# A change to a kernel

A Trainium2 kernel in raw Bass. Each change is traced through the code before it is run; then its result is given, and at the end why.

## The inputs

From the reference program:

~~~python
kernel_name = 'mk_seq_postln_d1_jaxref_r8_c4c50a'
~~~

The reference program's inputs, by name, type and shape:

~~~text
L0_attn_x: float32 [2, 1024, 256]
L0_attn_w_aq: float32 [4, 4, 256, 128]
L0_attn_w_ak: float32 [4, 256, 128]
L0_attn_w_av: float32 [4, 256, 128]
L0_attn_w_ao: float32 [4, 4, 128, 256]
L0_ffn_gate_w: float32 [256, 64]
L0_ffn_bias: float32 [64]
L0_ffn_w_gate: float32 [64, 256, 96]
L0_ffn_w_up: float32 [64, 256, 96]
L0_ffn_w_down: float32 [64, 96, 256]
L0_ffn_ws_gate: float32 [256, 96]
L0_ffn_ws_up: float32 [256, 96]
L0_ffn_ws_down: float32 [96, 256]
~~~

## The kernel

This version passes the check below. Parts that the changes do not touch are left out, as marked.

~~~python
from contextlib import ExitStack
import numpy as np
import concourse.bass as bass
from concourse import mybir
ALU = mybir.AluOpType
ACT = mybir.ActivationFunctionType
AX_X = mybir.AxisListType.X
F32 = mybir.dt.float32
F32R = mybir.dt.float32r
BF16 = mybir.dt.bfloat16
U32 = mybir.dt.uint32
P = 128
B, T, M = 2, 1024, 256
G, H, D = 4, 4, 128
NT = T // P
TILES = B * NT
MC = M // P
HD = H * D
NEG = -1e30
EPS = 1e-5
E, K, F = 64, 6, 96
# ... lines 22 to 25 left out
WB = 8
ROUNDS = PAIRS // WB
EB = 4
FB = 4
HALF = P // 2
# ... lines 31 to 38 stand in the diff
EXPERT_LINKS = 6
RING = 3
# ... lines 41 to 47 stand in the diff
        u, j = waiting.pop(0)
# ... lines 49 to 59 stand in the diff
                product()
            yield j
    def drain(below):
        while waiting and waiting[0][0] < below:
            product()
    def misc(i, g, h):
        out = {(0, 0): [("qkt", i, 1)], (0, 1): [("proj", i, 2)], (1, 0): [("qkt", i, 2)],
               (1, 1): [("proj", i, 3)], (2, 0): [("qkt", i, 3)]}.get((g, h), [])[:]
        p, n = i - 1, i + 1
        if n < TILES:
            out += {(1, 3): [("xt", n)], (2, 1): [("proj", n, "K")]}.get((g, h), [])
            if n % NT:
                out += {(2, 3): [("qkt", n, "K"), ("proj", n, 0)], (3, 1): [("qkt", n, 0), ("proj", n, 1)],
                        (3, 2): [("proj", n, "V")]}.get((g, h), [])
        if p >= 0:
            out += {(1, 2): [("outproj", p)], (1, 3): [("norm", p)], (2, 0): [("x1t", p)], (2, 1): [("rtr", p)],
                    (2, 2): [("pick", p, 0)], (2, 3): [("ht", p), ("pick", p, 1)], (3, 0): [("sd", p), ("pick", p, 2)],
                    (3, 1): [("pick", p, 3)], (3, 2): [("pick", p, 4)], (3, 3): [("pick", p, 5)]}.get((g, h), [])
        if p >= 1:
# ... lines 79 to 88 stand in the diff
            seq += [("qkt", i, "K"), ("proj", i, 0)]
            if i:
# ... lines 91 to 110 stand in the diff
            pass
    drain(UNITS)
    p = TILES - 1
    seq += [("pick", p - 1, 6), ("pick", p - 1, 7), ("count", p - 1), ("place", p - 1)]
    seq += [(s, p) for s in ("outproj", "norm", "x1t", "rtr")] + [("pick", p, 0), ("ht", p), ("pick", p, 1), ("sd", p)]
    seq += [("pick", p, n) for n in range(2, 8)] + [("count", p), ("place", p)]
    return seq
RINGED = ("xt", "proj", "qkt", "ptrans", "linv", "outproj", "x1t", "rtr", "ht", "count", "sd")
def ring_places(seq):
    places, n = {}, 0
    for s in seq:
        if s[0] in RINGED:
# ... lines 123 to 125 left out
SEQ = schedule()
PLACE, TURNS = ring_places(SEQ)
PT_AT = {s[1:]: n for n, s in enumerate(s for s in SEQ if s[0] == "ptrans")}
PT_ALL = len(PT_AT)
PROJ_AT = {s[1:]: n for n, s in enumerate(s for s in SEQ if s[0] == "proj")}
ROPE_AT = {k: n for n, k in enumerate(k for k in PROJ_AT if k[1] != "V")}
QKT_AT = {s[1:]: n for n, s in enumerate(s for s in SEQ if s[0] == "qkt")}
assert [s[1:] for s in SEQ if s[0] == "qkt"] == list(ROPE_AT)
def build(nc, x, w_aq, w_ak, w_av, w_ao, gate_w, bias, w_gate, w_up, w_down, ws_gate, ws_up, ws_down,
          rope_cos, rope_sin, out):
    slot_rows = nc.dram_tensor("slot_rows", (E * HALF, ROW), F32, kind="Internal").ap()
    expert_rows = nc.dram_tensor("expert_rows", (TOKENS * K, M), F32, kind="Internal").ap()
    z_rows = nc.dram_tensor("z_rows", (TOKENS, M), F32, kind="Internal").ap()
    xf = x.rearrange("b t m -> (b t) m")
    of = out.rearrange("b t m -> (b t) m")
    with ExitStack() as ctx:
        def sb(name, shape, dt, where=ctx):
            return where.enter_context(nc.sbuf_tensor(name, shape, dt))
        def sem(name):
            return ctx.enter_context(nc.semaphore(name))
        ident = sb("ident", [P, P], F32)
# ... lines 147 to 160 left out
        wr_hi = sb("wr_hi", [P, MC, 256], F32R)
        wr_lo = sb("wr_lo", [P, MC, 256], F32R)
        wsd_hi = sb("wsd_hi", [F, M], F32R)
        wsd_lo = sb("wsd_lo", [F, M], F32R)
        att = ExitStack()
        w_hi = sb("w_hi", [P, 6, H, MC, D], F32R, att)
        w_lo = sb("w_lo", [P, 6, H, MC, D], F32R, att)
# ... lines 168 to 176 stand in the diff
        sin_sb = sb("sin_sb", [P, NT, D // 2], F32, att)
        x_sb = sb("x_sb", [P, XB, M], F32, att)
        xt_hi = sb("xt_hi", [P, MC, P], F32R, att)
# ... lines 180 to 193 stand in the diff
        rstd = sb("rstd", [P, 1], F32, att)
        x1t_hi = sb("x1t_hi", [P, MC, P], F32R, att)
        x1t_lo = sb("x1t_lo", [P, MC, P], F32R, att)
        sig = sb("sig", [P, E + F], F32, att)
        hid = sb("hid", [P, F], F32, att)
        ht_hi = sb("ht_hi", [F, P], F32R, att)
        ht_lo = sb("ht_lo", [F, P], F32R, att)
        z_sb = sb("z_sb", [P, M], F32, att)
# ... lines 202 to 224 left out
        exp = ExitStack()
        wgu = sb("wgu", [P, WB, 2, 2, MC, F], F32, exp)
        wdn = sb("wdn", [F, WB, 2, M], F32, exp)
        srow = sb("srow", [P, WB, ROW], F32, exp)
        sxt = sb("sxt", [P, 2, MC, P], F32, exp)
        gexp = sb("gexp", [P, F], F32, exp)
        gsig = sb("gsig", [P, F], F32, exp)
        gact = sb("gact", [P, F], F32, exp)
        hid_t = sb("hid_t", [F, 2, P], F32, exp)
        hid_e = sb("hid_e", [P, 2, F], F32, exp)
        slot_now = sb("slot_now", [P, 1], F32, exp)
        mine = sb("mine", [P, K], F32, exp)
        mine_k = sb("mine_k", [P, K], F32, exp)
        slot_w = sb("slot_w", [P, WB], F32, exp)
        which = sb("which", [P, 1], F32, exp)
        goal = sb("goal", [P, 1], F32, exp)
        goal_u = sb("goal_u", [P, EB], U32, exp)
        nmr = sb("nmr", [P, FB, 1], F32, exp)
        erow = sb("erow", [P, EB, M], F32, exp)
        yk = sb("yk", [P, FB, K, M], F32, exp)
        zf = sb("zf", [P, FB, M], F32, exp)
        ysum = sb("ysum", [P, FB, M], F32, exp)
        fstats = sb("fstats", [P, 6], F32, exp)
        fmv = sb("fmv", [P, FB, 2], F32, exp)
        fve = sb("fve", [P, FB, 1], F32, exp)
        frs = sb("frs", [P, FB, 1], F32, exp)
        fout = sb("fout", [P, FB, M], F32, exp)
        exp.close()
        s_ps = ctx.enter_context(nc.psum_tensor("s_ps", [P, 2, T], F32))
        o_ps = ctx.enter_context(nc.psum_tensor("o_ps", [P, 512], F32))
        ring = ctx.enter_context(nc.psum_tensor("ring", [P, RING, 512], F32))
# ... lines 256 to 263 left out
        whi_ready = sem("whi_ready")
        wlo_ready = sem("wlo_ready")
        wlo_pool_ready = sem("wlo_pool_ready")
# ... lines 267 to 276 left out
        x_loaded = [sem(f"x_loaded{n}") for n in range(XB)]
# ... lines 278 to 280 left out
        proj_ready = sem("proj_ready")
        rot_ready = sem("rot_ready")
        qkt_ready = sem("qkt_ready")
        qk_hi_ready = sem("qk_hi_ready")
        scores_ready = sem("scores_ready")
# ... lines 286 to 291 stand in the diff
        o_ready = sem("o_ready")
        attn_ready = sem("attn_ready")
        var_ready = sem("var_ready")
        rstd_ready = sem("rstd_ready")
# ... lines 296 to 307 left out
        scattered = [sem(f"scattered{n}") for n in range(2)]
# ... lines 309 to 325 left out
        nmr_ready = sem("nmr_ready")
        half_ready = sem("half_ready")
        fout_ready = sem("fout_ready")
        fin_own = sem("fin_own")
# ... lines 330 to 349 stand in the diff
            eng.wait_ge(ring_read[r], turn + 1)
        def reader(ins, step):
            ins.then_inc(ring_read[PLACE[step][0]], 1)
        def bank(step):
            return ring[:, PLACE[step][0], :]
# ... lines 355 to 358 left out
        def _(sp):
            def load_x(i):
                sp.dma_start(x_sb[:, i % XB, :], xf[i * P:(i + 1) * P, :]).then_inc(x_loaded[i % XB], 16)
            load_x(0)
# ... lines 363 to 369 stand in the diff
                    sp.dma_start(sin_sb[:, :, :], rope_sin.rearrange("(n p) d -> p n d", p=P)).then_inc(table_loaded, 16)
            sp.dma_start(raw_r[:, :, 0:E], gate_w.rearrange("(p c) e -> p c e", c=MC)).then_inc(wr_loaded, 16)
            sp.dma_start(raw_r[:, :, E:E + F], ws_gate.rearrange("(p c) e -> p c e", c=MC)).then_inc(wr_loaded, 16)
# ... lines 373 to 378 stand in the diff
            sp.dma_start(slot_rows.rearrange("(p n) r -> p n r", p=P),
                         blank[:, :].rearrange("p (a r) -> p a r", a=1).to_broadcast([P, E * HALF // P, ROW])
                         ).then_inc(blank_stored, 16)
            def blank_experts(i):
                sp.dma_start(expert_rows[i * P * K:(i + 1) * P * K, :].rearrange("(p n) m -> p n m", p=P),
                             blank[:, 0:M].rearrange("p (a r) -> p a r", a=1).to_broadcast([P, K, M])
                             ).then_inc(experts_blank, 16)
            for s in SEQ:
                if s[0] == "xt" and 1 <= s[1] < TILES - 1:
                    i = s[1] + 1
                    if i >= XB:
                        sp.wait_ge(var_ready, i - XB + 1)
                    load_x(i)
                if s[0] == "proj" and s[2] == 3:
                    sp.wait_ge(proj_ready, PROJ_AT[s[1:]] + 1)
                    blank_experts(s[1])
                if s[0] == "sd":
                    i = s[1]
                    read(sp, s)
                    sp.dma_start(z_rows[i * P:(i + 1) * P, :], z_sb[:, :]).then_inc(z_stored, 16)
            sp.wait_ge(z_stored, 16 * TILES)
            sp.wait_ge(proj_ready, len(PROJ_AT))
            def load_pair(n, k):
                for a, w in enumerate((w_gate, w_up)):
                    sp.dma_start(wgu[:, k, :, a, :, :].rearrange("p e c f -> p e (c f)"),
                                 w[bass.ds(2 * n, 2), :, :].rearrange("e (p c) f -> p e (c f)", c=MC)
                                 ).then_inc(experts_loaded[k], 16)
                sp.dma_start(wdn[:, k, :, :], w_down[bass.ds(2 * n, 2), :, :].rearrange("e f m -> f e m")
                             ).then_inc(experts_loaded[k], 16)
            def load_slots(n, k):
                sp.dma_start(srow[:, k, :], slot_rows[bass.ds(n * P, P), :]).then_inc(srow_loaded[k], 16)
            for k in range(WB):
                load_pair(k, k)
            sp.wait_ge(attention_left, 1)
            for n in range(2):
                sp.wait_ge(scattered[n], 8 * K * TILES)
            for k in range(WB):
                load_slots(k, k)
            with sp.Fori(1, PAIRS // WB) as r:
                for k in range(WB):
                    sp.wait_ge(dn_ready, at(r, WB, k + 1 - WB))
                    load_slots(r * WB + k, k)
                    load_pair(r * WB + k, k)
            for n in range(EB):
                sp.wait_ge(erow_sent[n], 16 * (PAIRS // EB))
            def sums(t, k):
                used(sp, fvar_ready, t - FB + 1)
                sp.dma_start(yk[:, k, :, :], expert_rows[bass.ds(t * P * K, P * K), :].rearrange(
                    "(p k) m -> p k m", k=K)).then_inc(yk_loaded[k], 16)
                sp.dma_start(zf[:, k, :], z_rows[bass.ds(t * P, P), :]).then_inc(zf_loaded[k], 16)
            def store(t, k):
                sp.wait_ge(fout_ready, t + 1)
                sp.dma_start(of[bass.ds(t * P, P), :], fout[:, k, :]).then_inc(out_stored[k], 16)
            for k in range(FB):
                sums(k, k)
            with sp.Fori(1, TILES // FB) as r:
# ... lines 435 to 437 left out
            for k in range(FB):
                store(TILES - FB + k, k)
            for k in range(FB):
                sp.wait_ge(out_stored[k], 16 * (TILES // FB))
        @block.gpsimd
        def _(pool):
            own = [0]
            def link(ins):
                own[0] += 1
                ins.then_inc(pool_own, 1)
# ... lines 448 to 450 left out
            link(pool.memset(ident[:, :], 0.0))
            link(pool.affine_select(out=ident[:, :], in_=ident[:, :], compare_op=ALU.not_equal, fill=1.0, base=0,
                                    pattern=[[-1, P]], channel_multiplier=1))
            link(pool.tensor_copy(ident_bf[:, :], ident[:, :]))
# ... lines 455 to 463 left out
            link(pool.memset(row[:, :, :], 0.0))
            link(pool.iota(iota_e[:, :], pattern=[[1, E]], base=0, channel_multiplier=0,
                           allow_small_or_imprecise_dtypes=True))
            link(pool.iota(choice_far[:, :], pattern=[[1, K]], base=-int(FAR), channel_multiplier=0,
                           allow_small_or_imprecise_dtypes=True))
            pool.iota(token[:, :], pattern=[[0, 1]], base=-P, channel_multiplier=1,
# ... lines 470 to 488 stand in the diff
                    pool.tensor_tensor(rstd[:, :], var_eps[:, :], minus_half[:, :], ALU.pow).then_inc(rstd_ready, 1)
                if s[0] == "place":
                    i = s[1]
                    if i == 0:
                        pool.wait_ge(blank_stored, 16)
                    pool.wait_ge(placed, i + 1)
                    for k in range(K):
                        pool.indirect_dma_start(
                            slot_rows[:, :], bass.IndirectOffsetOnAxis(ap=slot_u[:, i % 2, k:k + 1], axis=0),
                            row[:, i % 2, :], None, bounds_check=E * HALF - 1, oob_is_err=False
                        ).then_inc(scattered[i % 2], 16)
# ... lines 500 to 510 left out
            pool.wait_ge(experts_blank, 16 * TILES)
# ... lines 512 to 514 left out
            def half(r, k):
                pool.wait_ge(yk_loaded[k], at(r, 16, 16))
                pool.tensor_tensor(yk[:, k, 0:3, :], yk[:, k, 0:3, :], yk[:, k, 3:6, :], ALU.add).then_inc(half_ready, 1)
# ... lines 518 to 520 left out
            with pool.Fori(0, TILES // FB) as r:
# ... lines 522 to 525 left out
                deviation(r, FB - 1)
        @block.scalar
        def _(act):
            def split(hi, raw):
# ... lines 530 to 536 stand in the diff
            split(wsd_hi[:, :], raw_d).then_inc(wmisc_hi_ready, 1)
            act.wait_ge(wmisc_lo_ready, 2)
            for s in SEQ:
                kind = s[0]
                if kind == "xt":
                    act.wait_ge(xt_ready, s[1] + 1)
                    if s[1] >= 1:
                        act.wait_ge(proj_ready, 6 * s[1])
                    split(xt_hi[:, :, :], bank(s)[:, 0:MC * P].rearrange("p (c t) -> p c t", c=MC)
                          ).then_inc(xt_hi_ready, 1)
                if kind == "proj" and s[2] == "V":
# ... lines 548 to 554 stand in the diff
                    if name == "K":
                        if i == NT:
                            act.wait_ge(scores_ready, HEADS // B)
                        c = i % NT * P
                        dst, src = kt_hi[:, :, c:c + P], bank(s).rearrange("p (g t) -> p g t", g=G)
                    else:
                        u = i * G + name
                        dst, src = qt_hi[:, u % 2, :], bank(s)
                        if u >= 2:
# ... lines 564 to 577 stand in the diff
                                   accum_out=row_sum[:, u % 2, h:h + 1]).then_inc(probs_ready, 1)
                if kind == "ptrans":
                    n = PT_AT[s[1:]]
# ... lines 581 to 593 stand in the diff
                        act.wait_ge(rtr_ready, s[1])
                    split(x1t_hi[:, :, :], bank(s)[:, 0:MC * P].rearrange("p (c t) -> p c t", c=MC)
                          ).then_inc(x1t_hi_ready, 1)
                if kind == "rtr":
# ... lines 598 to 600 left out
                    act.activation(sig[:, :], bank(s)[:, 0:E + F], ACT.Exp, scale=-1.0).then_inc(exp_ready, 1)
                if kind == "ht":
# ... lines 603 to 605 left out
                    split(ht_hi[:, :], bank(s)[0:F, 0:P]).then_inc(ht_hi_ready, 1)
            act.wait_ge(attention_left, 1)
            def slots_in(n, k):
                act.wait_ge(st_ready, n + 1)
                used(act, gu_ready, n - 1)
                act.activation(sxt[:, k % 2, :, :], s_ps[:, k % 2, 0:MC * P].rearrange("p (c s) -> p c s", c=MC),
                               ACT.Copy).then_inc(sxt_ready, 1)
            def gate_exp(n, k):
                act.wait_ge(gu_ready, n + 1)
                used(act, hid_e_ready, n)
                act.activation(gexp[:, :], s_ps[:, k % 2, 512:512 + F], ACT.Exp, scale=-1.0
                               ).then_inc(gexp_ready, 1)
            def hidden_in(r, k):
# ... lines 619 to 621 left out
                act.activation(hid_t[:, k % 2, :], ring[0:F, 2, 0:P], ACT.Copy).then_inc(hid_t_ready, 1)
            def rows_out(r, k):
# ... lines 624 to 626 left out
                act.activation(erow[:, k % EB, :], ring[:, k % 2, 0:M], ACT.Copy, scale=slot_w[:, k:k + 1]
# ... lines 628 to 654 left out
            with act.Fori(1, TILES // FB) as r:
# ... lines 656 to 658 left out
        def _(pe):
# ... lines 660 to 664 left out
            for s in SEQ:
# ... lines 666 to 668 left out
                if kind == "xt":
                    i = s[1]
                    pe.wait_ge(x_loaded[i % XB], 16 * (i // XB + 1))
                    xc = x_sb[:, i % XB, :].rearrange("t (p c) -> t c p", c=MC)
                    for c in range(MC):
                        ins = pe.transpose(bank(s)[:, c * P:(c + 1) * P], xc[:, c, :], ident[:, :])
                    ins.then_inc(xt_ready, 1)
                if kind == "proj":
# ... lines 677 to 679 left out
                    pe.wait_ge(whi_ready, n + 1)
                    if n < 4:
                        pe.wait_ge(wlo_ready, n + 1)
                    else:
                        pe.wait_ge(wlo_pool_ready, n - 3)
                    for c in range(MC):
                        for xp, wp in PASSES:
                            ins = pe.matmul(bank(s), (xt_hi, xt_lo)[xp][:, c, :], (w_hi, w_lo)[wp][:, n, :, c, :],
                                            start=(c == 0 and xp == wp == 0), stop=(c == MC - 1 and xp == 1))
                    ins.then_inc(proj_ready, 1)
                if kind == "qkt":
# ... lines 691 to 708 stand in the diff
                        e = min(a + 512, width)
                        last = e == width
                        for qp, kp in PASSES:
                            pe.matmul(s_ps[:, n % 2, c + a:c + e], q[qp], k[kp][:, a:e],
                                      start=(qp == kp == 0), stop=(qp == 1 and not last))
                        if last:
                            ins = pe.matmul(s_ps[:, n % 2, c + e - P:c + e], ident_bf[:, :], causal_bf[:, :],
                                            start=False, stop=True)
# ... lines 717 to 748 stand in the diff
                    ins.then_inc(attn_ready, 1)
                if kind == "x1t":
                    i = s[1]
                    pe.wait_ge(x1_ready, i + 1)
                    xc = row[:, i % 2, 0:M].rearrange("t (p c) -> t c p", c=MC)
                    for c in range(MC):
                        ins = pe.transpose(bank(s)[:, c * P:(c + 1) * P], xc[:, c, :], ident[:, :])
                    ins.then_inc(x1t_ready, 1)
                if kind == "rtr":
                    read(pe, ("x1t", s[1]))
                    pe.wait_ge(wmisc_lo_ready, 2)
                    for c in range(MC):
                        for xp, wp in PASSES:
                            ins = pe.matmul(bank(s)[:, 0:E + 2 * F], (x1t_hi, x1t_lo)[xp][:, c, :],
                                            (wr_hi, wr_lo)[wp][:, c, :],
                                            start=(c == 0 and xp == wp == 0), stop=(c == MC - 1 and xp == 1))
                    ins.then_inc(rtr_ready, 1)
                if kind == "ht":
                    read(pe, ("rtr", s[1]))
                    pe.transpose(bank(s)[0:F, 0:P], hid[:, :], ident[:, :]).then_inc(ht_ready, 1)
                if kind == "count":
                    pe.wait_ge(chose_ready, s[1] + 1)
                    pe.matmul(bank(s)[:, 0:E], before_bf[:, :], chose[:, :], start=True, stop=False)
                    pe.matmul(bank(s)[:, 0:E], ones_bf[:, :], taken[:, :], start=False, stop=True
                              ).then_inc(count_ready, 1)
                if kind == "sd":
                    read(pe, ("ht", s[1]))
                    for n, (hp, wp) in enumerate(PASSES):
                        ins = pe.matmul(bank(s)[:, 0:M], (ht_hi, ht_lo)[hp][:, :], (wsd_hi, wsd_lo)[wp][:, :],
                                        start=(n == 0), stop=(n == 2))
                    ins.then_inc(sd_ready, 1)
            pe.wait_ge(attention_left, 1)
            def slots_t(r, k):
# ... lines 782 to 784 left out
                xc = srow[:, k, 0:M].rearrange("t (p c) -> t c p", c=MC)
                for c in range(MC):
                    ins = pe.transpose(s_ps[:, k % 2, c * P:(c + 1) * P], xc[:, c, :], ident[:, :])
                ins.then_inc(st_ready, 1)
            def gate_up(r, k):
# ... lines 790 to 793 left out
                for e in range(2):
                    half = slice(e * HALF, (e + 1) * HALF)
                    for c in range(MC):
                        ins = pe.matmul(s_ps[half, k % 2, 512:512 + 2 * F], sxt[:, k % 2, c, half],
                                        wgu[:, k, e, :, c, :], start=(c == 0), stop=(c == MC - 1))
                ins.then_inc(gu_ready, 1)
            def hidden_t(r, k):
# ... lines 801 to 803 left out
                pe.transpose(ring[0:F, 2, 0:P], hid_e[:, k % 2, :], ident[:, :]).then_inc(htr_ready, 1)
            def down(r, k):
# ... lines 806 to 808 left out
                for e in range(2):
                    half = slice(e * HALF, (e + 1) * HALF)
                    ins = pe.matmul(ring[half, k % 2, 0:M], hid_t[:, k % 2, half], wdn[:, k, e, :],
                                    start=True, stop=True)
                ins.then_inc(dn_ready, 1)
# ... lines 814 to 829 left out
            down(ROUNDS - 1, WB - 1)
        @block.vector
        def _(dve):
            def low(lo, raw, hi):
# ... lines 834 to 840 stand in the diff
            dve.wait_ge(bias_loaded, 16)
            dve.wait_ge(const_ready, 2)
            dve.wait_ge(table_loaded, 32)
            links = [0]
            def later(ins):
                links[0] += 1
                ins.then_inc(dve_own, 1)
            def settled():
                dve.wait_ge(dve_own, links[0])
            def after(ins):
                later(ins)
                settled()
# ... lines 853 to 858 left out
            for s in SEQ:
                kind = s[0]
                if kind == "xt":
                    dve.wait_ge(xt_hi_ready, s[1] + 1)
                    reader(low(xt_lo[:, :, :], bank(s)[:, 0:MC * P].rearrange("p (c t) -> p c t", c=MC),
                               xt_hi[:, :, :]), s)
                if kind == "proj" and s[2] != "V":
# ... lines 866 to 872 stand in the diff
                    reader(dve.tensor_tensor(q_sin[:, :, :, :].rearrange("p h a d -> p (h a) d"), src,
                                             wide(sin_sb[:, i % NT, :], 2 * H), ALU.mult), s)
                if kind == "qkt":
                    i, name = s[1:]
                    dve.wait_ge(qk_hi_ready, QKT_AT[s[1:]] + 1)
                    if name == "K":
                        kt_cols = slice(i % NT * P, (i % NT + 1) * P)
                        reader(low(kt_lo[:, :, kt_cols], bank(s).rearrange("p (g t) -> p g t", g=G),
                                   kt_hi[:, :, kt_cols]), s)
# ... lines 882 to 921 stand in the diff
                if kind == "x1t":
                    dve.wait_ge(x1t_hi_ready, s[1] + 1)
                    reader(low(x1t_lo[:, :, :], bank(s)[:, 0:MC * P].rearrange("p (c t) -> p c t", c=MC),
                               x1t_hi[:, :, :]), s)
                if kind == "rtr":
# ... lines 927 to 929 left out
                    after(dve.tensor_scalar(sig[:, :], sig[:, :], 1.0, None, ALU.add))
                    after(dve.reciprocal(sig[:, :], sig[:, :]))
                    after(dve.tensor_tensor(hid[:, :], bank(s)[:, E:E + F], sig[:, E:], ALU.mult))
                    reader(dve.tensor_tensor(hid[:, :], bank(s)[:, E + F:E + 2 * F], hid[:, :], ALU.mult), s)
                if kind == "pick":
                    i, part = s[1:]
                    settled()
                if kind == "pick" and part == 0:
                    after(dve.tensor_tensor(biased[:, :], sig[:, 0:E], bias_sb[:, :], ALU.add))
# ... lines 939 to 941 left out
                if kind == "pick" and part == 1:
                    after(dve.tensor_tensor(group[:, :], top2[:, :, 0], top2[:, :, 1], ALU.add))
                    later(dve.max(group_top[:, :], group[:, :]))
                if kind == "pick" and part == 2:
                    after(dve.max_index(group_at[:, :], group_top[:, :], group[:, :]))
                    later(dve.tensor_copy(group_atf[:, :], group_at[:, :]))
                if kind == "pick" and part == 3:
                    after(dve.tensor_tensor(kept4[:, :, :], each(iota_e[:, 0:EG], KG),
                                            wide(group_atf[:, 0:KG], EG), ALU.is_equal))
                    later(dve.tensor_reduce(kept[:, :], kept4[:, :, :], AX_X, ALU.add))
                if kind == "pick" and part == 4:
                    dve.tensor_tensor(open_[:, :].rearrange("p (g e) -> p g e", g=EG),
                                      biased[:, :].rearrange("p (g e) -> p g e", g=EG),
                                      each(kept[:, :], E // EG), ALU.mult)
                    after(dve.tensor_scalar(barred[:, :], kept[:, :], 1.0, -NEG, ALU.subtract, ALU.mult))
                    later(dve.tensor_tensor(open_[:, :].rearrange("p (g e) -> p g e", g=EG),
                                            open_[:, :].rearrange("p (g e) -> p g e", g=EG),
                                            each(barred[:, :], E // EG), ALU.add))
                if kind == "pick" and part == 5:
                    after(dve.max(top8[:, :], open_[:, :]))
                    after(dve.max_index(top_at[:, :], top8[:, :], open_[:, :]))
                    later(dve.tensor_copy(top_atf[:, :], top_at[:, :]))
                if kind == "pick" and part == 6:
                    after(dve.tensor_tensor(onehot[:, :, :], wide(iota_e[:, :], K),
# ... lines 966 to 971 left out
                if kind == "pick" and part == 7:
                    after(dve.tensor_tensor(onehot_s[:, :, :], onehot[:, :, :], wide(sig[:, 0:E], K), ALU.mult))
                    dve.tensor_reduce(top_s[:, :], onehot_s[:, :, :], AX_X, ALU.add).then_inc(picked, 1)
# ... lines 975 to 991 left out
                if kind == "place":
# ... lines 993 to 1001 left out
                    dve.tensor_copy(slot_u[:, i % 2, :], row[:, i % 2, S_AT:S_AT + K]).then_inc(placed, 1)
            dve.wait_ge(placed, TILES)
# ... lines 1004 to 1006 left out
            def after2(r, ins):
                links[0] += 1
                ins.then_inc(dve_own2, 1)
# ... lines 1010 to 1012 left out
            def expert_round(r):
                links[0] = 0
                for k in range(WB):
# ... lines 1016 to 1026 left out
                    place = after2(r, dve.scalar_tensor_tensor(mine_k[:, :], srow[:, k, S_AT:S_AT + K],
# ... lines 1028 to 1042 left out
                    dve.tensor_tensor(hid_e[:, k % 2, :], gate_up[:, F:], gsig[:, :], ALU.mult).then_inc(hid_e_ready, 1)
# ... lines 1044 to 1047 left out
            def add(r, ins):
                links[0] += 1
                ins.then_inc(fin_own, 1)
                dve.wait_ge(fin_own, at(r, SUM_LINKS * FB, links[0]))
            def add_up(r, k):
# ... lines 1053 to 1062 left out
                dve.tensor_scalar(fve[:, k, :], fmv[:, k, 1:2], EPS, None, ALU.add).then_inc(fvar_ready, 1)
# ... lines 1064 to 1086 left out
def kernel(**inputs):
# ... lines 1088 to 1093 left out
    for name, a in [(n, np.ascontiguousarray(inputs[n])) for n in _INS] + [("rope_cos", cos), ("rope_sin", sin)]:
        arrays[f"in_{name}_dram"] = a
        args.append(nc.dram_tensor(f"in_{name}_dram", a.shape, _mybir.dt.from_np(a.dtype), kind="ExternalInput").ap())
    args.append(nc.dram_tensor("out_0_dram", (B, T, M), F32, kind="ExternalOutput").ap())
# ... lines 1098 to 1100 left out
~~~

## The check

Each version is built for the chip and then run in the instruction-level simulator with its race detector on. The run must end, and the outputs must be finite and agree with the reference within bounds. A version can fail by a data race, a semaphore race, a deadlock, NaN or inf, wrong values, a read of memory that it has not written, or a refusal by the build. The simulator fills memory that was never written with NaN and refuses most reads of bytes that still belong to an earlier tile. The race detector takes semaphore waits and drains, with what follows from them, as order. Queue order serves between TensorE's matmuls and transposes, except in the row-tile case below; on another engine it does not order a compute instruction's write after an earlier compute instruction's read, whatever the distance. It also counts as data races, when nothing orders them, two engines on one PSUM bank and 32-partition quadrant, reads included; two matmuls from different row tiles of one tiling mode into one bank and quadrant; and two Pool instructions in which different Q7 cores both read or both write the same 16 partitions, the cores being counted from each operand's start partition. A wait on an engine's compute instruction covers its earlier compute instructions. Most reads of SBUF or PSUM bytes last written under another tensor's name are refused, padding included.

## Change 1, to the kernel above

~~~diff
--- before.py
+++ after.py
@@ -31,8 +31,9 @@
 TOKENS = B * T
 W_AT, S_AT, T_AT, ROW = M, M + K, M + 2 * K, M + 16
 FAR = 1.0e5
-UNITS = TILES * G
-HEADS = UNITS * H
+U = 2
+UNITS = TILES * G * H // U
+HEADS = UNITS * U
 PTB = 3
 LAG = 2
 SUM_LINKS = 4
@@ -41,7 +42,11 @@
 XB = 3
 BLOCKS = ["K", "V", 0, 1, 2, 3]
 def blocks(u):
-    return u // G % NT + 1
+    return u * U // (G * H) % NT + 1
+def steps(u):
+    return (blocks(u) + 1) // 2
+def keys(u, j):
+    return range(2 * j, min(2 * j + 2, blocks(u)))
 def schedule():
     seq, waiting = [], []
     def product():
@@ -49,11 +54,11 @@
         if j == 0:
             seq.append(("linv", u))
         seq.append(("pv", u, j))
-        if j == blocks(u) - 1:
+        if j == steps(u) - 1:
             seq.append(("omul", u))
     def lagging(n):
-        u, h = divmod(n, H)
-        for j in range(-(-h * blocks(u) // H), -(-(h + 1) * blocks(u) // H)):
+        u, h = divmod(n, U)
+        for j in range(-(-h * steps(u) // U), -(-(h + 1) * steps(u) // U)):
             seq.append(("ptrans", u, j))
             waiting.append((u, j))
             if len(waiting) > LAG:
@@ -79,10 +84,9 @@
             out += {(0, 0): [("pick", p - 1, 6)], (0, 1): [("pick", p - 1, 7)], (0, 2): [("count", p - 1)],
                     (0, 3): [("place", p - 1)]}.get((g, h), [])
         return out
-    late = H + 1
+    late = U + 1
     for n in range(HEADS):
-        u, h = divmod(n, H)
-        i, g = divmod(u, G)
+        i, g, h = n // (G * H), n // H % G, n % H
         if n % (NT * G * H) == 0:
             if i == 0:
                 seq += [("xt", 0), ("proj", 0, "K")]
@@ -91,20 +95,20 @@
                 for m in range(n - late, n):
                     for _ in lagging(m):
                         pass
-                drain(u)
+                drain(n // U)
             seq += [("qkt", i, 0), ("proj", i, 1), ("proj", i, "V")]
-        seq.append(("score", u, h))
+        seq.append(("score", n))
         before = n - late
         first = True
         if before >= 0 and before // (NT * G * H) == n // (NT * G * H):
             for _ in lagging(before):
                 if first:
-                    seq.append(("exp", u, h))
+                    seq.append(("exp", n))
                 first = False
         if first:
-            seq.append(("exp", u, h))
+            seq.append(("exp", n))
         if (g, h) == (1, 2):
-            drain(i * G)
+            drain(i * G * H // U)
         seq += misc(i, g, h)
     for m in range(HEADS - late, HEADS):
         for _ in lagging(m):
@@ -168,9 +172,11 @@
         wo = sb("wo", [P, G * H, M], F32, att)
         kt_hi = sb("kt_hi", [P, G, T], F32R, att)
         kt_lo = sb("kt_lo", [P, G, T], F32R, att)
-        v_sb = sb("v_sb", [P, NT, G * D], F32, att)
-        probs = sb("probs", [P, 2, H, T], F32, att)
-        pt = sb("pt", [P, PTB, HD], F32, att)
+        v_hi = sb("v_hi", [P, NT, G * D], F32R, att)
+        v_lo = sb("v_lo", [P, NT, G * D], F32R, att)
+        probs = sb("probs", [P, 2, U, T], F32, att)
+        pt_hi = sb("pt_hi", [P, PTB, 2 * U * P], F32R, att)
+        pt_lo = sb("pt_lo", [P, PTB, 2 * U * P], F32R, att)
         qt_hi = sb("qt_hi", [P, 2, HD], F32R, att)
         qt_lo = sb("qt_lo", [P, 2, HD], F32R, att)
         cos_sb = sb("cos_sb", [P, NT, D // 2], F32, att)
@@ -180,14 +186,12 @@
         xt_lo = sb("xt_lo", [P, MC, P], F32R, att)
         q_cos = sb("q_cos", [P, H, 2, D // 2], F32, att)
         q_sin = sb("q_sin", [P, H, 2, D // 2], F32, att)
-        q_rot = sb("q_rot", [P, H, 2, D // 2], F32, att)
         neg_max = sb("neg_max", [P, 8], F32, att)
-        row_sum = sb("row_sum", [P, 2, H], F32, att)
-        inv_sum = sb("inv_sum", [P, 2, H], F32, att)
-        inv_row = sb("inv_row", [P, HD], F32, att)
+        row_sum = sb("row_sum", [P, 2, U], F32, att)
+        inv_sum = sb("inv_sum", [P, 2, U], F32, att)
+        inv_row = sb("inv_row", [P, U * P], F32, att)
         ot = sb("ot", [P, G, HD], F32, att)
         row = sb("row", [P, 2, ROW], F32, att)
-        y_sb = sb("y_sb", [P, M], F32, att)
         stats = sb("stats", [P, 6], F32, att)
         mean_var = sb("mean_var", [P, 2], F32, att)
         var_eps = sb("var_eps", [P, 1], F32, att)
@@ -286,6 +290,8 @@
         max_ready = sem("max_ready")
         probs_ready = sem("probs_ready")
         ptrans_ready = sem("ptrans_ready")
+        pt_hi_ready = sem("pt_hi_ready")
+        v_hi_ready = sem("v_hi_ready")
         pv_done = sem("pv_done")
         inv_ready = sem("inv_ready")
         linv_ready = sem("linv_ready")
@@ -330,20 +336,23 @@
         out_stored = [sem(f"out_stored{n}") for n in range(FB)]
         block = ctx.enter_context(nc.Block())
         def score_cols(n):
-            few = blocks(n // H) <= 4
+            few = blocks(n // U) <= 4
             start = 512 * (n // 2 % 2) if few else 0
-            return slice(start, start + blocks(n // H) * P)
+            return slice(start, start + blocks(n // U) * P)
         def scores_used(n):
-            few = blocks(n // H) <= 4 and (n < 2 or blocks((n - 2) // H) <= 4)
+            few = blocks(n // U) <= 4 and (n < 2 or blocks((n - 2) // U) <= 4)
             return n - 3 if few else n - 1
         def at(b, per, n):
             return b * per + n
-        w_raw = probs[:, :, :, :].rearrange("p s h t -> p (s h t)")[:, 0:6 * H * MC * D].rearrange(
-            "p (n x) -> p n x", n=6)
+        IN_PROBS = 2 * U * T // (H * MC * D)
+        raw_p = probs[:, :, :, :].rearrange("p s h t -> p (s h t)").rearrange("p (n x) -> p n x", n=IN_PROBS)
+        raw_o = wo[:, :, :].rearrange("p h m -> p (h m)").rearrange("p (n x) -> p n x", x=H * MC * D)
+        def w_raw(n):
+            return raw_p[:, n, :] if n < IN_PROBS else raw_o[:, n - IN_PROBS, :]
         w_hi_f = w_hi[:, :, :, :, :].rearrange("p n h c d -> p n (h c d)")
         w_lo_f = w_lo[:, :, :, :, :].rearrange("p n h c d -> p n (h c d)")
-        raw_r = v_sb[:, 0, :].rearrange("p (c n) -> p c n", c=MC)
-        raw_d = v_sb[0:F, 1, 0:M]
+        raw_r = ot[:, 0, :].rearrange("p (c n) -> p c n", c=MC)
+        raw_d = ot[0:F, 1, 0:M]
         PASSES = ((0, 0), (0, 1), (1, 0))
         def read(eng, step):
             r, turn = PLACE[step]
@@ -363,7 +372,7 @@
             for n, name in enumerate(BLOCKS):
                 src = {"K": w_ak, "V": w_av}.get(name)
                 src = w_aq[name] if src is None else src
-                sp.dma_start(w_raw[:, n, :].rearrange("p (h y) -> p h y", h=H),
+                sp.dma_start(w_raw(n).rearrange("p (h y) -> p h y", h=H),
                              src.rearrange("h (p c) d -> p h (c d)", c=MC)).then_inc(w_loaded[n], 16)
                 if n == 0:
                     sp.dma_start(cos_sb[:, :, :], rope_cos.rearrange("(n p) d -> p n d", p=P)).then_inc(table_loaded, 16)
@@ -373,6 +382,7 @@
             sp.dma_start(raw_r[:, :, E + F:], ws_up.rearrange("(p c) e -> p c e", c=MC)).then_inc(wr_loaded, 16)
             sp.dma_start(raw_d, ws_down).then_inc(wsd_loaded, 16)
             load_x(1)
+            sp.wait_ge(wlo_pool_ready, 2)
             sp.dma_start(wo[:, :, :], w_ao.rearrange("g h d m -> d (g h) m")).then_inc(wo_loaded, 16)
             sp.dma_start(bias_sb[:, :], bias.rearrange("(a e) -> a e", a=1).to_broadcast([P, E])).then_inc(bias_loaded, 16)
             sp.wait_ge(const_ready, 1)
@@ -470,19 +480,16 @@
                       allow_small_or_imprecise_dtypes=True).then_inc(const_ready, 1)
             for n in (4, 5):
                 pool.wait_ge(whi_ready, n + 1)
-                pool.tensor_tensor(w_lo_f[:, n, :], w_raw[:, n, :], w_hi_f[:, n, :].bitcast(F32), ALU.subtract
+                pool.tensor_tensor(w_lo_f[:, n, :], w_raw(n), w_hi_f[:, n, :].bitcast(F32), ALU.subtract
                                    ).then_inc(wlo_pool_ready, 1)
             def stand(n):
                 used(pool, stood, n)
                 pool.tensor_tensor(pool_cell[:, 0:1], minus_half[:, :], minus_half[:, :], ALU.mult).then_inc(stood, 1)
             for s in SEQ:
                 if s[0] == "proj" and s[2] != "V":
-                    n = ROPE_AT[s[1:]]
                     read(pool, s)
-                    if n >= 1:
-                        pool.wait_ge(qkt_ready, n)
-                    pool.tensor_tensor(q_rot[:, :, 0, :], q_cos[:, :, 0, :], q_sin[:, :, 1, :], ALU.subtract)
-                    pool.tensor_tensor(q_rot[:, :, 1, :], q_cos[:, :, 1, :], q_sin[:, :, 0, :], ALU.add
+                    pool.tensor_tensor(q_cos[:, :, 0, :], q_cos[:, :, 0, :], q_sin[:, :, 1, :], ALU.subtract)
+                    pool.tensor_tensor(q_cos[:, :, 1, :], q_cos[:, :, 1, :], q_sin[:, :, 0, :], ALU.add
                                        ).then_inc(rot_ready, 1)
                 if s[0] == "outproj":
                     pool.wait_ge(var_ready, s[1] + 1)
@@ -530,7 +537,7 @@
                 return act.activation(hi, raw, ACT.Copy)
             for n in range(6):
                 act.wait_ge(w_loaded[n], 16)
-                split(w_hi_f[:, n, :], w_raw[:, n, :]).then_inc(whi_ready, 1)
+                split(w_hi_f[:, n, :], w_raw(n)).then_inc(whi_ready, 1)
             act.wait_ge(wr_loaded, 48)
             split(wr_hi[:, :, :], raw_r).then_inc(wmisc_hi_ready, 1)
             act.wait_ge(wsd_loaded, 16)
@@ -548,7 +555,7 @@
                     act.wait_ge(proj_ready, PROJ_AT[s[1:]] + 1)
                     if s[1] == NT:
                         act.wait_ge(pv_done, PT_ALL // B)
-                    reader(act.activation(v_sb[:, s[1] % NT, :], bank(s), ACT.Copy), s)
+                    split(v_hi[:, s[1] % NT, :], bank(s)).then_inc(v_hi_ready, 1)
                 if kind == "qkt":
                     i, name = s[1:]
                     act.wait_ge(qkt_ready, QKT_AT[s[1:]] + 1)
@@ -564,14 +571,13 @@
                             act.wait_ge(scores_ready, H * (u - 1))
                     split(dst, src).then_inc(qk_hi_ready, 1)
                 if kind == "exp":
-                    u, h = s[1:]
-                    n = u * H + h
+                    n = s[1]
+                    u, h = divmod(n, U)
                     act.wait_ge(max_ready, n + 1)
                     if u < 2:
-                        act.wait_ge(wlo_ready, 4)
-                        act.wait_ge(wlo_pool_ready, 2)
+                        act.wait_ge(wlo_ready, IN_PROBS)
                     else:
-                        act.wait_ge(ptrans_ready, PT_AT[(u - 2, blocks(u - 2) - 1)] + 1)
+                        act.wait_ge(ptrans_ready, PT_AT[(u - 2, steps(u - 2) - 1)] + 1)
                         act.wait_ge(inv_ready, u - 1)
                     act.activation(probs[:, u % 2, h, 0:blocks(u) * P], s_ps[:, n % 2, score_cols(n)], ACT.Exp,
                                    bias=neg_max[:, n % 8:n % 8 + 1],
@@ -581,13 +587,14 @@
                     act.wait_ge(ptrans_ready, n + 1)
                     if n >= PTB:
                         act.wait_ge(pv_done, n - PTB + 1)
-                    reader(act.activation(pt[:, n % PTB, :], bank(s), ACT.Copy), s)
+                    cols = slice(0, len(keys(*s[1:])) * U * P)
+                    split(pt_hi[:, n % PTB, cols], bank(s)[:, cols]).then_inc(pt_hi_ready, 1)
                 if kind == "linv":
                     u = s[1]
                     act.wait_ge(linv_ready, u + 1)
                     if u >= 1:
                         act.wait_ge(o_ready, u)
-                    reader(act.activation(inv_row[:, :], bank(s), ACT.Copy), s)
+                    reader(act.activation(inv_row[:, :], bank(s)[:, 0:U * P], ACT.Copy), s)
                 if kind == "x1t":
                     act.wait_ge(x1t_ready, s[1] + 1)
                     if s[1] >= 1:
@@ -691,18 +698,18 @@
                     pe.wait_ge(rot_ready, QKT_AT[s[1:]] + 1)
                     for h in range(H):
                         ins = pe.transpose(bank(s)[:, h * P:(h + 1) * P],
-                                           q_rot[:, h, :, :].rearrange("p a d -> p (a d)"), ident[:, :])
+                                           q_cos[:, h, :, :].rearrange("p a d -> p (a d)"), ident[:, :])
                     ins.then_inc(qkt_ready, 1)
                 if kind == "score":
-                    u, h = s[1:]
-                    (i, g), n = divmod(u, G), u * H + h
+                    n = s[1]
+                    i, g, h, u = n // (G * H), n // H % G, n % H, n // U
                     read(pe, ("qkt", i, g))
                     if h == 0:
                         read(pe, ("qkt", i, "K"))
                     heads_done = scores_used(n)
                     if heads_done > 0:
                         pe.wait_ge(probs_ready, heads_done)
-                    q = [z[:, u % 2, h * P:(h + 1) * P] for z in (qt_hi, qt_lo)]
+                    q = [z[:, n // H % 2, h * P:(h + 1) * P] for z in (qt_hi, qt_lo)]
                     k = [z[:, g, :] for z in (kt_hi, kt_lo)]
                     width, c = blocks(u) * P, score_cols(n).start
                     for a in range(0, width, 512):
@@ -717,32 +724,37 @@
                     ins.then_inc(scores_ready, 1)
                 if kind == "ptrans":
                     u, j = s[1:]
-                    pe.wait_ge(probs_ready, H * (u + 1))
-                    for h in range(H):
-                        ins = pe.transpose(bank(s)[:, h * P:(h + 1) * P], probs[:, u % 2, h, j * P:(j + 1) * P],
-                                           ident[:, :])
+                    pe.wait_ge(probs_ready, U * (u + 1))
+                    for n, t in enumerate(keys(u, j)):
+                        for h in range(U):
+                            ins = pe.transpose(bank(s)[:, (n * U + h) * P:(n * U + h + 1) * P],
+                                               probs[:, u % 2, h, t * P:(t + 1) * P], ident[:, :])
                     ins.then_inc(ptrans_ready, 1)
                 if kind == "pv":
                     u, j = s[1:]
-                    (i, g), n = divmod(u, G), PT_AT[s[1:]]
+                    i, g, n = u * U // (G * H), u * U // H % G, PT_AT[s[1:]]
                     read(pe, ("ptrans", u, j))
-                    if g == 0 and j == blocks(u) - 1:
+                    if u * U % (G * H) == 0 and j == steps(u) - 1:
                         read(pe, ("proj", i, "V"))
                     if j == 0 and u >= 1:
                         pe.wait_ge(o_ready, u)
-                    pe.matmul(o_ps[:, :], v_sb[:, j, g * D:(g + 1) * D], pt[:, n % PTB, :],
-                              start=(j == 0), stop=(j == blocks(u) - 1)).then_inc(pv_done, 1)
+                    for m, t in enumerate(keys(u, j)):
+                        for vp, pp in PASSES:
+                            ins = pe.matmul(o_ps[:, 0:U * P], (v_hi, v_lo)[vp][:, t, g * D:(g + 1) * D],
+                                            (pt_hi, pt_lo)[pp][:, n % PTB, m * U * P:(m + 1) * U * P],
+                                            start=(t == 0 and vp == pp == 0), stop=(t == blocks(u) - 1 and vp == 1))
+                    ins.then_inc(pv_done, 1)
                 if kind == "linv":
                     u = s[1]
                     pe.wait_ge(inv_ready, u + 1)
-                    for h in range(H):
+                    for h in range(U):
                         ins = pe.transpose(bank(s)[:, h * P:(h + 1) * P],
                                            inv_sum[:, u % 2, h:h + 1].to_broadcast([P, P]), ident[:, :])
                     ins.then_inc(linv_ready, 1)
                 if kind == "outproj":
                     i = s[1]
                     pe.wait_ge(wo_loaded, 16)
-                    pe.wait_ge(o_ready, G * (i + 1))
+                    pe.wait_ge(o_ready, G * H // U * (i + 1))
                     for h in range(G * H):
                         ins = pe.matmul(bank(s)[:, 0:M], ot[:, h // H, (h % H) * P:(h % H + 1) * P], wo[:, h, :],
                                         start=(h == 0), stop=(h == G * H - 1))
@@ -834,7 +846,7 @@
                 return dve.tensor_tensor(lo, raw, hi.bitcast(F32), ALU.subtract)
             for n in range(4):
                 dve.wait_ge(whi_ready, n + 1)
-                low(w_lo_f[:, n, :], w_raw[:, n, :], w_hi_f[:, n, :]).then_inc(wlo_ready, 1)
+                low(w_lo_f[:, n, :], w_raw(n), w_hi_f[:, n, :]).then_inc(wlo_ready, 1)
             dve.wait_ge(wmisc_hi_ready, 2)
             low(wr_lo[:, :, :], raw_r, wr_hi[:, :, :]).then_inc(wmisc_lo_ready, 1)
             low(wsd_lo[:, :], raw_d, wsd_hi[:, :]).then_inc(wmisc_lo_ready, 1)
@@ -866,7 +878,7 @@
                     i, n = s[1], ROPE_AT[s[1:]]
                     dve.wait_ge(proj_ready, PROJ_AT[s[1:]] + 1)
                     if n >= 1:
-                        dve.wait_ge(rot_ready, n)
+                        dve.wait_ge(qkt_ready, n)
                     src = bank(s).rearrange("p (x d) -> p x d", d=D // 2)
                     dve.tensor_tensor(q_cos[:, :, :, :].rearrange("p h a d -> p (h a) d"), src,
                                       wide(cos_sb[:, i % NT, :], 2 * H), ALU.mult)
@@ -882,40 +894,47 @@
                     else:
                         u = i * G + name
                         reader(low(qt_lo[:, u % 2, :], bank(s), qt_hi[:, u % 2, :]), s)
+                if kind == "proj" and s[2] == "V":
+                    dve.wait_ge(v_hi_ready, s[1] + 1)
+                    reader(low(v_lo[:, s[1] % NT, :], bank(s), v_hi[:, s[1] % NT, :]), s)
                 if kind == "score":
-                    u, h = s[1:]
-                    n = u * H + h
+                    n = s[1]
                     dve.wait_ge(scores_ready, n + 1)
                     dve.tensor_reduce(neg_max[:, n % 8:n % 8 + 1], s_ps[:, n % 2, score_cols(n)], AX_X, ALU.max,
                                       negate=True).then_inc(max_ready, 1)
                 if kind == "ptrans" and s[2] == 0:
                     u = s[1]
-                    dve.wait_ge(probs_ready, H * (u + 1))
+                    dve.wait_ge(probs_ready, U * (u + 1))
                     if u >= 2:
                         dve.wait_ge(linv_ready, u - 1)
                     dve.reciprocal(inv_sum[:, u % 2, :], row_sum[:, u % 2, :]).then_inc(inv_ready, 1)
+                if kind == "ptrans":
+                    n = PT_AT[s[1:]]
+                    dve.wait_ge(pt_hi_ready, n + 1)
+                    cols = slice(0, len(keys(*s[1:])) * U * P)
+                    reader(low(pt_lo[:, n % PTB, cols], bank(s)[:, cols], pt_hi[:, n % PTB, cols]), s)
                 if kind == "omul":
                     u = s[1]
-                    i, g = divmod(u, G)
+                    i, g, h = u * U // (G * H), u * U // H % G, u * U % H
                     read(dve, ("linv", u))
-                    dve.wait_ge(pv_done, PT_AT[(u, blocks(u) - 1)] + 1)
+                    dve.wait_ge(pv_done, PT_AT[(u, steps(u) - 1)] + 1)
                     if i >= 1:
                         dve.wait_ge(attn_ready, i)
-                    dve.tensor_tensor(ot[:, g, :], o_ps[:, :], inv_row[:, :], ALU.mult).then_inc(o_ready, 1)
+                    dve.tensor_tensor(ot[:, g, h * P:(h + U) * P], o_ps[:, 0:U * P], inv_row[:, :], ALU.mult).then_inc(o_ready, 1)
                 if kind == "outproj":
                     i = s[1]
                     dve.wait_ge(attn_ready, i + 1)
-                    reader(dve.tensor_tensor(y_sb[:, :], bank(s)[:, 0:M], x_sb[:, i % XB, :], ALU.add), s)
+                    if i >= 2:
+                        dve.wait_ge(scattered[i % 2], 16 * K * (i // 2))
+                    reader(dve.tensor_tensor(row[:, i % 2, 0:M], bank(s)[:, 0:M], x_sb[:, i % XB, :], ALU.add), s)
                     read(dve, s)
-                    after(dve.bn_stats(stats[:, :], y_sb[:, :]))
+                    after(dve.bn_stats(stats[:, :], row[:, i % 2, 0:M]))
                     after(dve.bn_aggr(mean_var[:, :], stats[:, :]))
                     dve.tensor_scalar(var_eps[:, :], mean_var[:, 1:2], EPS, None, ALU.add).then_inc(var_ready, 1)
                 if kind == "norm":
                     i = s[1]
                     dve.wait_ge(rstd_ready, i + 1)
-                    if i >= 2:
-                        dve.wait_ge(scattered[i % 2], 16 * K * (i // 2))
-                    dve.tensor_scalar(row[:, i % 2, 0:M], y_sb[:, :], mean_var[:, 0:1], rstd[:, 0:1],
+                    dve.tensor_scalar(row[:, i % 2, 0:M], row[:, i % 2, 0:M], mean_var[:, 0:1], rstd[:, 0:1],
                                       ALU.subtract, ALU.mult).then_inc(x1_ready, 1)
                     after(dve.tensor_scalar(token[:, :], token[:, :], float(P), None, ALU.add))
                     dve.tensor_copy(row[:, i % 2, T_AT:T_AT + 1], token[:, :])
~~~

### Trace

1. Hunks in the diff's order.
- Constants: `U = 2`, `UNITS` = 16·4·4/2 = 128, `HEADS` = 256; new `steps`, `keys`.
- `schedule`: `late = U + 1` = 3 (was 5), per-unit indices, drain bounds.
- SBUF: `v_sb` and `pt` become hi/lo F32R pairs; `probs` halves; `q_rot` and `y_sb` go.
- Semaphores `pt_hi_ready`, `v_hi_ready`.
- `w_raw(n)` in `probs` and `wo`; `raw_r`, `raw_d` in `ot`; SP waits `wlo_pool_ready` 2.
- Pool: RoPE in place in `q_cos`.
- ACT: splits for V and `ptrans`; `exp` indices.
- PE: `score`, `ptrans`, `pv` (three passes), `linv`, `outproj` counts.
- DVE: V low part, `pt_lo`, `omul` halves, residual straight into `row`.

2. Staging. `IN_PROBS` = 2·2·1024/1024 = 4, so blocks 0-3 lie in `probs` and blocks 4, 5 in `wo` parts 0, 1. Could the `w_ao` load overwrite raw weights still being read? Pool waits `whi_ready` 5 and 6 before its subtractions, so ACT's reads are covered, and SP waits `wlo_pool_ready` 2 ahead of the `wo` DMA. That closes it. Those Pool waits depend only on weight DMAs issued earlier by SP, so this adds no cycle. `exp` for u < 2 waits `wlo_ready` 4, covering both readers of each `probs` part.

3. `raw_r` takes `ot[:, 0, :]`, 512 floats = 2·256; `raw_d` takes 256 floats of row 1. DVE's first `omul` writes `ot[:, 0, 0:256]` after its own `low` read it. Queue order on DVE does not protect that write, but ACT executes `act.wait_ge(wmisc_lo_ready, 2)` before its loop, and DVE waits on later ACT increments. Ordered.

4. RoPE: Pool writes both halves of `q_cos`, each from its own half plus `q_sin`, so neither instruction reads what the other overwrites. DVE's next write waits `qkt_ready, n`, which follows `rot_ready`; PE's read and Pool's reads are covered.

5. V and `pt`. ACT splits, DVE waits `v_hi_ready` or `pt_hi_ready`, then reads the same ring bank. The two bank reads are therefore serial, and one `reader` increment per turn remains. `pt_lo[n % 3]` is rewritten only after ACT's wait `pv_done` ≥ n − 2, passed on through `pt_hi_ready`. `pv` waits `read(pe, ("ptrans", u, j))`, which covers both parts. An odd last step has one key: 256 columns written, 256 read. PSUM output is 256 columns of one bank; `start` is true only at t = 0, pass (0, 0), and `stop` only on the last (1, 0) pass. No fault in values.

6. `row` in `outproj`: the wait on `scattered[i % 2]` moved with the first write. The later in-place `norm` write follows `after(bn_stats)`, which settles the read. Fine.

7. SBUF per partition: V adds 16 KiB, `probs` loses 16, `pt` adds 6, `q_rot` loses 2, `y_sb` 1 and `inv_row` 1, so about +2 KiB. The total cannot be formed, since allocation lines are left out.

8. Is `exp` safe from a cycle with `ptrans`? For u with four steps, `exp(2u)` waits for ptrans (u − 2, 3), which follows it in `SEQ`. PE does not wait on that `exp` to issue it: it needs `probs_ready` 2(u − 1), already met, and a ring bank whose reader stands before the `exp`. No cycle.

9. Does `omul` still come late enough for `outproj`? DVE's `omul` has `if i >= 1: dve.wait_ge(attn_ready, i)`, so a unit of tile i needs `outproj(i − 1)`. That step is placed by `misc` at (g, h) = (1, 2), n = 16i + 6, after `lagging` for that n. With late = 3 the tile's first `lagging` comes at n = 16i + 3.

Tile 1: steps = 1. ptrans(8, 0) is at n = 19 and ptrans(9, 0) at 21, where unit 7 is produced. `outproj(0)` follows at n = 22. Unit 8 is still waiting. Fine.

Tile 2: steps = 2, units 16 and 17. n = 35: (16,0); 36: (16,1); 37: (17,0), product (16,0); 38: (17,1), product (16,1) and `omul(16)`. Then `outproj(1)`. DVE blocks at `omul(16)`, but PE still reaches `outproj(1)`: its `o_ready` 16 is met by omuls 0-15, and the ring turn three back is `linv(16)` (then `proj(2,3)`, ptrans(17,1)), whose reader is ACT and does not need this omul. Released. Tile 3 has the same step count.

10. Tile 4: `blocks` = 5, `steps` = 3, units 32 and 33. `lagging` gives h = 0 the range 0..2 and h = 1 the range 2..3. Two entries of unit 31 wait on entry.
- n = 67: (32,0), (32,1); both entries of unit 31 are produced.
- n = 68: (32,2); product (32,0).
- n = 69: (33,0), product (32,1); (33,1), product (32,2), which appends `omul(32)`.
- n = 70: before = 67 = unit 33, h = 1; (33,2), product (33,0), hence `linv(33)` and `pv(33, 0)`. Only then does `misc(4, 1, 2)` append `outproj(3)`.

The drain at (1, 2) is `drain(32)` and moves nothing: `waiting[0]` is (33, 1).

11. Engines at that point. DVE at `omul(32)`: i = 32·2//16 = 4, so it waits `attn_ready` ≥ 4. `attn_ready` is incremented only by PE's `outproj`, and 0, 1, 2 give 3. PE must pass `pv(33, 0)`, with `if j == 0 and u >= 1: pe.wait_ge(o_ready, u)`, thus `o_ready` ≥ 33. `o_ready` is incremented once per `omul`; 0-31 give 32, and the 33rd is `omul(32)`. `outproj(3)` stands behind this wait on PE's queue. PE may even stop sooner, since ptrans(33, 2) and `linv(33)` need banks or reads that the stalled DVE supplies. Can another engine raise either semaphore? No printed line does. The cycle is DVE `omul(32)` → `outproj(3)` → `pv(33, 0)` → `omul(32)`.

12. Check against the old numbers: late = 5 put a tile's first `lagging` at 16i + 5 and the second at 16i + 6. With 8 blocks these give ptrans 0-3 of the first unit only, so its `omul` fell after `outproj`. Shorter units with late = 3 removed that slack, which confirms the cycle is new.

13. Weighing. Staging, hi/lo splits, in-place RoPE and ring counts close on printed waits; space has a small unresolved growth. The cycle in tile 4 rests only on static program order and semaphore counts, so it holds on every schedule. The forecast is a hang: PE and DVE waiting on each other in tile 4, with ACT, Pool and SP stopping behind them.

Verdict before the run: it deadlocks (chance of passing: 3 in 100).

### Result

The version deadlocked.

~~~text
DeadlockException: Deadlock detected!
simulate(): machine quiescent with 30 timeline(s) still parked — deadlock:
  core 0 I-14507: parked on SemWait { wait: SyncWait { sync_type: semaphore, id: 148, ant_name: Some("attn_ready"), wait_mode: sem_ge_imm, wait_value: Some(4), wait_reg: None }, receive_overhead_ns: 7 }
  core 0 I-1918: parked on SemWait { wait: SyncWait { sync_type: semaphore, id: 147, ant_name: Some("o_ready"), wait_mode: sem_ge_imm, wait_value: Some(33), wait_reg: None }, receive_overhead_ns: 8 }
  core 0 I-6260: parked on SemWait { wait: SyncWait { sync_type: semaphore, id: 147, ant_name: Some("o_ready"), wait_mode: sem_ge_imm, wait_value: Some(33), wait_reg: None }, receive_overhead_ns: 29 }
[cut]
~~~

## Trying a fix

Steps 10 and 11 found it: `attn_ready` 4 is DVE's `omul(32)`, and `o_ready` 33 fits PE's `pv(33, 0)` and ACT's `linv(33)`; the list is cut. A repair must put `outproj(3)`, with its drain, before `omul(32)`; position (1, 0) does so in every tile.

~~~diff
--- before.py
+++ after.py
@@ -78,5 +78,5 @@
                         (3, 2): [("proj", n, "V")]}.get((g, h), [])
         if p >= 0:
-            out += {(1, 2): [("outproj", p)], (1, 3): [("norm", p)], (2, 0): [("x1t", p)], (2, 1): [("rtr", p)],
+            out += {(1, 0): [("outproj", p)], (1, 3): [("norm", p)], (2, 0): [("x1t", p)], (2, 1): [("rtr", p)],
                     (2, 2): [("pick", p, 0)], (2, 3): [("ht", p), ("pick", p, 1)], (3, 0): [("sd", p), ("pick", p, 2)],
                     (3, 1): [("pick", p, 3)], (3, 2): [("pick", p, 4)], (3, 3): [("pick", p, 5)]}.get((g, h), [])
@@ -108,5 +108,5 @@
         if first:
             seq.append(("exp", n))
-        if (g, h) == (1, 2):
+        if (g, h) == (1, 0):
             drain(i * G * H // U)
         seq += misc(i, g, h)
~~~

At n = 16i + 4 all steps of unit 8i are transposed, but at most `steps` − 2 have their product, so `omul(8i)` follows `outproj(i - 1)` in every tile. The moved drain still supplies the earlier omuls. `place(i - 2)` stands at (0, 3), so the `row` wait is met. Space is unchanged, and the run got past the build. A race or value fault in later tiles that the hang hid remains the main risk. Chance of passing: 85 in 100.

The patched version passed the check.

The pass confirms the order at (1, 0) and that the hang hid no second fault that the check sees; it was not run on a chip. The patch cures the cycle. It gives up part of the lag: in tiles 1 and 9 the drain produces units 7 and 71 early. The forecast's "at most `steps` − 2" fails at one step, where it gives −1; there no product of unit 8i stands yet. The drain's move was not tested alone. The try's "must" is too strict: `outproj(3)` may also stand behind `omul(32)`, as in tiles 2 and 3 of step 9, so long as it precedes `pv(33, 0)` in PE's list and nothing it needs waits for that `omul`. The try's reason for the `row` wait names the wrong step: the wait of `outproj(i - 1)` counts up to `place(i - 3)`, which stands in the tile before, so it is met.

## Why change 1 failed

The deciding rule comes from the code: each engine runs its list in order, so a step that frees a buffer must not stand behind one that needs the buffer rewritten. Before the change only the place of `outproj` in `SEQ` kept this; no wait did. The Trainium skill on debugging hangs names unsatisfiable semaphore waits as a cause, so a chip would hang too (not run).

The trace in hindsight. The forecast was right, by the right cause. Steps 10 and 11 decided it, with the very counts of the message.

One statement in step 11 is false: "PE may even stop sooner, since ptrans(33, 2) and `linv(33)` need banks or reads that the stalled DVE supplies". With the banks taken in turn (lines 123 to 125 are left out), those last held ptrans(33, 0) and ptrans(33, 1). DVE reads both, and writes the reciprocal for unit 33, before `omul(32)`, so PE reaches `pv(33, 0)`. The two waits for `o_ready` 33 in the message bear this out: of the printed waits only PE's `pv(33, 0)` and ACT's `linv(33)` ask for that count.

Step 7's open space total is settled by the build having produced a program, and the patched version changes no allocation. Step 9's release of tiles 2 and 3 recounts correctly. Step 8's first claim is too wide: for units 48, 49, 112 and 113 the unit u - 2 has only three steps, so `exp(2u)` waits for ptrans(u - 2, 2), which precedes it. Its conclusion stands.

To carry over. When a change alters the units or the lag in a static software-pipelined schedule, expand the order for each distinct step count. Check that the step freeing a shared buffer precedes, on its own queue, any step that waits, directly or through other engines, for the first overwrite of that buffer, and that nothing the freeing step needs waits for that overwrite.
